# A change to a kernel

A Trainium2 kernel in raw Bass. Each change is traced through the code before it is run; then its result is given, and at the end why.

## The inputs

The reference program's inputs, by name, type and shape:

~~~text
L0_attn_x: float32 [2, 1024, 256]
L0_attn_W_K: float32 [16, 128, 256]
L0_attn_W_Q: float32 [16, 128, 256]
L0_attn_W_V: float32 [16, 128, 256]
L0_attn_W_O: float32 [256, 2048]
L0_ffn_router_weight: float32 [32, 256]
L0_ffn_e_score_correction_bias: float32 [32]
L0_ffn_gate_proj: float32 [32, 128, 256]
L0_ffn_up_proj: float32 [32, 128, 256]
L0_ffn_down_proj: float32 [32, 256, 128]
L0_ffn_shared_gate: float32 [256, 256]
L0_ffn_shared_up: float32 [256, 256]
L0_ffn_shared_down: float32 [256, 256]
~~~

## The kernel

This version passes the check below. Parts that the changes do not touch are left out, as marked.

~~~python
import concourse.bass as bass
import numpy as np
from concourse import mybir
from contextlib import ExitStack
F32 = mybir.dt.float32
F32R = mybir.dt.float32r
BF16 = mybir.dt.bfloat16
ALU = mybir.AluOpType
ACT = mybir.ActivationFunctionType
AX = mybir.AxisListType
P = 128
B, S, D = 2, 1024, 256
H, DH = 16, 128
E, I, SI = 32, 128, 256
G, TOPG, TOPK = 8, 4, 8
SCALE = 2.5
EPS = 1e-5
MASKED = 1.0e30
NEVER = -3.0e38
ND = D // P
NT = S // P
NQ = 512
NC = S // NQ
BC = NQ // P
PAIRS = H // 2
EX = E + SI // I
PAIR = """
# ... lines 28 to 32 left out
START = """
# ... lines 34 to 36 left out
MIDDLE = """
# ... lines 38 to 43 left out
ROUTE = """
# ... lines 45 to 50 left out
LAST = """
# ... lines 52 to 56 left out
def items(order):
    return [(w[0], *(int(i) for i in w[1:].split(".")), *([0] * ("." not in w))) for w in order.split()]
PROJ = [(1, "q", 0), (1, "k", 0), (1, "q", 1), (1, "k", 1),
        (0, "q", 0), (0, "k", 0), (0, "q", 1), (0, "k", 1)] + [(None, "v", n) for n in range(NT // 2)]
NX = len(PROJ)
X_OWN = 4
WARM = 52
ROWS = 2 * NT
TRS = 2 * (BC + NT)
BANKED = TRS + 2 * 2 * NC
NP = B * PAIRS
STATS, APPLY = 2 * BC + 1, BC + 4
TILES = 96
PT = TILES // 2
WORD = 16
BIG = 16384.0
GU = 2 * ND * I
RING, WC = 8, 2 * GU
PRE, WITH_PRE = 6, 5
PRE_LAST = EX - PRE * WITH_PRE
NEWTON = range(NC, B * NC + 2)
NS = B * NT
NTASK = NS + B * PT
LEAD, DEALT_BEHIND = 4, (26, 34, 42, 50)
NSH = SI // I
TAIL = 36
COMBINE = NT + PT + 6
LAST_ROUTED = NT + B * PT - 1
BY_DVE = 5
BY_PE = NT - BY_DVE
ADDS = NT * TOPK + BY_DVE * TOPK
YQ, XQ, GATHERS = 4, 4, 60
SCATTER_FROM, GATHER_FROM = 15, 15 + NT * TOPK // 2
def dealt():
    shared = [("s", 0, i) for i in range(NT)]
    result = shared[:LEAD]
    del shared[:LEAD]
    for u in range(B * PT):
        result.append(("m", *divmod(u, PT)))
        if u in DEALT_BEHIND:
            result.append(shared.pop(0))
    return result + shared + [("s", 1, i) for i in range(NT)]
TASKS = dealt()
def is_rows(g):
    return g < NTASK and TASKS[g][0] == "m"
def routed_at(u):
    return TASKS.index(("m", *divmod(u, PT)))
def step_items(n):
    result = [("A", n + 2, 0)] * (n + 2 < NTASK) + [("E", n + 4, 0)] * is_rows(n + 4)
    return result + [("B", n + 1, 0)] * (n + 1 < NTASK) + [("C", n, 0)]
# ... lines 107 to 113 left out
        step = step_items(n)
# ... lines 115 to 120 left out
def tail_items():
    result, late = [], [("F", 1, k * NT + t) for k in range(TOPK) for t in range(BY_DVE)]
    for n in range(TAIL, NTASK):
        if n >= LAST_ROUTED:
            result += late[:BY_DVE]
            del late[:BY_DVE]
        result += step_items(n)
        if n >= COMBINE and 2 * (n - COMBINE) < NT * TOPK:
            result += [("F", 0, 2 * (n - COMBINE)), ("F", 0, 2 * (n - COMBINE) + 1)]
        if n > LAST_ROUTED:
            result += [("D", t, n - LAST_ROUTED - 1) for t in range(BY_DVE, NT)]
    return result + late + [("S", t, 0) for t in range(BY_DVE, NT)]
def woven(order, extra):
    result = list(order)
    for n, item in reversed(list(enumerate(extra))):
        result.insert((n + 1) * len(order) // (len(extra) + 1), item)
    return result
START, PAIR, MIDDLE = items(START), items(PAIR), items(MIDDLE)
ROUTE, LAST = items(ROUTE), items(LAST) + after_attention()
SLOTS = woven(PAIR, [("G", 0, n) for n in range(10)] + [("K", 0, 0), ("Q", 0, 0)])
DISPATCH = woven(PAIR, [("K", 0, n) for n in range(1, 7)] + [("J", 0, 0), ("Z", 0, 0)]
                 + [("K", 0, n) for n in range(7, 19)])
def flat(t):
    return t[:, :, :].rearrange("p a b -> p (a b)")
def walk(order):
    count = {"TW": 0, "V": 0, "XYLMQJZ": 0}
    for kind, k, n in order:
        group = next((g for g in count if kind in g), None)
        yield kind, k, n, count.get(group)
        if group:
            count[group] += 1
def count_of(order, what):
    return next(m for *item, m in walk(order) if tuple(item) == what)
def t_count(k, n):
    return [0, BC, BC + NT, 2 * BC + NT][k] + n
def uses(order):
    return sum(kind in "XYLMQJZ" for kind, _, _ in order)
def runs():
    result, x_before = [], uses(START)
    for first, end, order in [(0, PAIRS - 1, PAIR), (PAIRS - 1, PAIRS, MIDDLE), (PAIRS, PAIRS + 1, ROUTE),
                              (PAIRS + 1, PAIRS + 2, SLOTS), (PAIRS + 2, PAIRS + 3, DISPATCH),
                              (PAIRS + 3, NP - 1, PAIR),
                              (NP - 1, NP, LAST)]:
        result.append((first, end, order, x_before))
        x_before += (end - first) * uses(order)
    return result
RUNS = runs()
X_ROUTE, X_SLOTS, X_DISPATCH, X_LAST = RUNS[2][3], RUNS[3][3], RUNS[4][3], RUNS[-1][3]
def each_pair(engine, pair, unroll_from=NP, loop_to=NP):
    for first, end, order, x_before in RUNS:
        b = first // PAIRS
        if end - first == 1 or first >= unroll_from:
            for p in range(first, end):
                pair(b, p, order, (p - first) * NX + x_before)
        else:
            with engine.Fori(first, min(end, loop_to) if first < loop_to else end) as p:
                pair(b, p, order, (p - first) * NX + x_before)
            for p in range(loop_to, end) if first < loop_to else ():
                pair(b, p, order, (p - first) * NX + x_before)
def pow_count(q):
    return sum(5 if n in NEWTON else 1 for n in range(q))
def apply_count(q):
    return sum(BC if n in NEWTON else APPLY for n in range(q))
def norm_of(order, half):
    return half + B * NC if order in (ROUTE, LAST) else half
def gathered(i):
    return i % NT, i // NT
def scored(k):
    return ((k + 1) // 2) % 2, (k + 1) % 2, k == 3
def width(r):
    return P * (r + 1)
def first_column(r):
    return P if width(r) == NQ + P else 0
def key_cuts(r):
    cut = NQ - first_column(r)
    return [(0, min(cut, max(width(r), 2 * P)))] + [(cut, width(r))] * (width(r) > cut)
def layer(nc, x, w_a, w_b, w_o, router, bias, experts, out):
    with ExitStack() as ctx:
        build(nc, ctx, x, w_a, w_b, w_o, router, bias, experts, out)
def build(nc, ctx, x, w_a, w_b, w_o, router, bias, experts, out):
    def sb(name, shape, dt=F32, until=ctx):
        return until.enter_context(nc.sbuf_tensor(name, shape, dt))
    def sem(name):
        return ctx.enter_context(nc.semaphore("s_" + name))
    ws = nc.dram_tensor("ws", [EX, P, 2 * GU], F32, kind="Internal").ap()
    xs = [nc.dram_tensor(f"xs_{b}", [TILES * P, D], F32, kind="Internal").ap() for b in range(B)]
    acc = sb("acc", [P, B * NT, D])
    xT_hi = sb("xT_hi", [P, ND, B * S], F32R)
    xT_lo = sb("xT_lo", [P, ND, B * S], F32R)
    ident, later_keys = sb("ident", [P, P]), sb("later_keys", [P, S], BF16)
    zero, neg_half = sb("zero", [P, 1]), sb("neg_half", [P, 1])
    xn = sb("xn", [P, NT, D])
    stats, mv = sb("stats", [P, 2, BC, 6]), sb("mv", [P, 2, BC, 2])
    var, inv = sb("var", [P, 2, BC]), sb("inv", [P, 2, BC])
    tmp, tmp2, scale = sb("tmp", [P, 2, BC]), sb("tmp2", [P, 2, BC]), sb("scale", [P, 2, BC])
    raw_a, a_hi, a_lo = sb("raw_a", [P, 1024]), sb("a_hi", [P, 1024], F32R), sb("a_lo", [P, 1024], F32R)
    raw_b = sb("raw_b", [P, 512])
    neg_max = sb("neg_max", [P, NT])
    row_sum, inv_sum = sb("row_sum", [P, NC, BC]), sb("inv_sum", [P, NC, BC])
    rw, bias_bc = sb("router_w", [P, ND, E]), sb("bias_bc", [P, E])
    rw_hi, rw_lo = sb("router_hi", [P, ND, E], F32R), sb("router_lo", [P, ND, E], F32R)
    earlier = sb("earlier", [P, G, G])
    score, biased = sb("score", [P, NT, E]), sb("biased", [P, NT, E])
    pair_a, pair_b, group = sb("pair_a", [P, NT, G]), sb("pair_b", [P, NT, G]), sb("group", [P, NT, G])
    rank, kept = sb("rank", [P, NT, G]), sb("kept", [P, NT, G])
    best, taken = sb("best", [P, NT, 8]), sb("taken", [P, NT, E])
    total, inv_total = sb("total", [P, NT]), sb("inv_total", [P, NT])
    coeff = sb("coeff", [P, NT, E])
    below, thr = sb("below", [P, E, E], BF16), sb("thr", [P, NT])
    tri, ones = sb("tri", [P, P], BF16), sb("ones", [P, P], BF16)
    chosen, seen = sb("chosen", [P, NT, E], BF16), sb("seen", [P, NT + 1, E], BF16)
    slots = [sb(f"slots{b}", [P, NT, TOPK], mybir.dt.int32) for b in range(B)]
    ck = [sb(f"ck{b}", [P, NT, TOPK]) for b in range(B)]
    tiles, base, end = sb("tiles", [P, E]), sb("base", [P, E]), sb("end", [P, E])
    number, owner = sb("number", [1, TILES]), sb("owner", [1, TILES])
    number_int = owner[:, :].bitcast(mybir.dt.int32)
    need = [sb(f"need{b}", [1, TOPK], mybir.dt.int32) for b in range(B)]
    owners = [sb(f"owners{b}", [1, TILES // WORD], mybir.dt.int32) for b in range(B)]
    bit, gain = sb("bit", [1, TILES]), sb("gain", [1, TILES])
    bits = sb("bits", [1, TILES // WORD])
    ends = [sb(f"ends{b}", [1, E], mybir.dt.int32) for b in range(B)]
    expT_b1, counts_b1 = raw_a[0:E, :], raw_b[:, 0:(NT + 1) * E]
    with ExitStack() as attention:
        prob = [sb(f"prob{c}", [P, BC, NQ * (c + 1)], F32, attention) for c in range(NC)]
        pT_hi = [sb(f"pT_hi{n}", [P, NQ], F32R, attention) for n in range(3)]
        pT_lo = [sb(f"pT_lo{n}", [P, NQ], F32R, attention) for n in range(3)]
        split_to = [sb(f"split_to{n}", [P, 2 * GU], F32R, attention) for n in range(2)]
        raw = [sb(f"raw{n}", [P, GU], F32, attention) for n in range(2)]
        sb("above_raw", [P, 1312], F32, attention)
        v_hi = [sb(f"v_hi{a}", [P, NT, DH], F32R, attention) for a in range(2)]
        v_lo = [sb(f"v_lo{a}", [P, NT, DH], F32R, attention) for a in range(2)]
        v_raw = sb("v_raw", [P, NT, DH], F32, attention)
        q_hi = [sb(f"q_hi{a}", [P, S], F32R, attention) for a in range(2)]
        q_lo = [sb(f"q_lo{a}", [P, S], F32R, attention) for a in range(2)]
        k_hi = [sb(f"k_hi{a}", [P, S], F32R, attention) for a in range(2)]
        k_lo = [sb(f"k_lo{a}", [P, S], F32R, attention) for a in range(2)]
        b_hi, b_lo = [sb(w, [P, 512], F32R, attention) for w in ("b_hi", "b_lo")]
        raw_o = sb("raw_o", [P, 2, D], F32, attention)
        o_hi = [sb(f"o_hi{a}", [P, D], F32R, attention) for a in range(2)]
        o_lo = [sb(f"o_lo{a}", [P, D], F32R, attention) for a in range(2)]
        pL_hi, pL_lo = [sb(w, [P, 2 * P], F32R, attention) for w in ("pL_hi", "pL_lo")]
        z_hi, z_lo = [sb(w, [P, NQ], F32R, attention) for w in ("z_hi", "z_lo")]
    with ExitStack() as routing:
        sb("below_split", [P, 6 * S + 6 * NQ], F32, routing)
        room_b0 = [sb(f"room{n}", [P, S], F32, routing) for n in range(3)]
        counts_b0 = sb("counts", [P, (NT + 1) * E], F32, routing)
        expT_b0 = sb("expT", [E, S], F32, routing)
    ring_cols = sb("ring", [P, RING * WC], F32R)
    above_ring = sb("above_ring", [P, 4 * D])
    shared_gu = [sb(f"shared_gu{n}", [P, 2 * GU], F32R)[:, :] for n in range(NSH)]
    shared_down = [sb(f"shared_down{n}", [P, D])[:, :] for n in range(NSH)]
    down_cols = sb("ring_down", [P, RING * D])
    ring_down = [down_cols[:, n * D:(n + 1) * D] for n in range(RING)]
    ring = [ring_cols[:, n * WC:(n + 1) * WC] for n in range(RING)]
    later = sb("later", [P, 4 * D])
    with ExitStack() as routing:
        room_b1 = [sb(f"late_room{n}", [P, S], F32, routing) for n in range(3)]
    yg = [sb(f"yg{n}", [P, D])[:, :] for n in range(24)]
    yg += [t[:, d, n * D:(n + 1) * D].bitcast(F32) for t in (xT_hi, xT_lo) for d in range(ND) for n in range(S // D)]
    yg += [t[:, n * D:(n + 1) * D] for t, count in ((later, 4), (above_ring, 4), (raw_a, 4)) for n in range(count)]
    yg += [xn[:, t, :] for t in range(NT)]
    xq = [sb(f"xq{n}", [P, 4, D])[:, :, :] for n in range(XQ)]
# ... lines 283 to 288 left out
    rank_parts = [[rooms[b][1][:, n * NQ:(n + 1) * NQ].rearrange("p (t g h) -> p t g h", g=G, h=G)
                   for n in range(2)] for b in range(B)]
    expT, counts = [expT_b0[:, :], expT_b1], [counts_b0[:, :], counts_b1]
    thr_int = slots[0][:, 0, 0:NT]
    sheet = [rooms[0][1][:, 0:P + 96], raw_b[:, 288:512]]
# ... lines 294 to 296 left out
    ps_s = [ctx.enter_context(nc.psum_tensor(f"ps_s{n}", [P, S], F32)) for n in range(2)]
    ps_t = [ctx.enter_context(nc.psum_tensor(f"ps_t{n}", [P, NQ], F32)) for n in range(2)]
    ps_z = ctx.enter_context(nc.psum_tensor("ps_z", [P, NQ], F32))
    ps_x = ctx.enter_context(nc.psum_tensor("ps_x", [P, NQ], F32))
# ... lines 301 to 304 left out
    ps_y = [ps_t[1][:, :], ps_z[:, :]]
    s_const, s_load = sem("const"), [sem(f"load{n}") for n in range(B * NT // 2)]
    s_in, s_router = sem("in"), sem("router")
    s_raw_a, s_raw_b = sem("raw_a"), sem("raw_b")
# ... lines 309 to 321 left out
    s_raw, s_pre = [sem(f"raw{n}") for n in range(2)], sem("pre_split")
    s_ws = [sem(f"ws{n}") for n in range(2)]
    s_ring, s_w = [sem(f"ring{n}") for n in range(RING)], sem("weights")
    s_xq, s_xT, s_xs_hi, s_xs_lo = [sem(f"xq{n}") for n in range(XQ)], sem("xT"), sem("xs_hi"), sem("xs_lo")
    s_gu, s_silu, s_h = sem("gu"), sem("silu"), sem("h")
# ... lines 327 to 336 left out
    CONSTS = 23 + WORD
    X_SCORES = [X0 + x_before + count_of(order, ("M", b, 0)) + 1
                for b, (order, x_before) in enumerate([(ROUTE, X_ROUTE), (LAST, X_LAST)])]
    X_RANKS = [X0 + x_before + count_of(order, ("Q", b, 0)) + 1
               for b, (order, x_before) in enumerate([(SLOTS, X_SLOTS), (LAST, X_LAST)])]
    X_NEED = [X0 + x_before + count_of(order, ("Z", b, 0)) + 1
              for b, (order, x_before) in enumerate([(DISPATCH, X_DISPATCH), (LAST, X_LAST)])]
    X_TOKENS = X0 + X_LAST + count_of(LAST, ("Y", 2 * NC - 1, ND - 1)) + 1
    def done(g):
        what, b, i = TASKS[g]
        return (s_y, 2 * (b * PT + i) + 2) if what == "m" else (s_y_shared, b * NT + i + 1)
    def y_done(b, t):
        return b * TILES + t
    def load_x(engine, n):
        b, t = divmod(2 * n, NT)
        engine.dma_start(acc[:, 2 * n:2 * n + 2, :],
                         x[b, t * P:(t + 2) * P, :].rearrange("(t p) d -> p t d", p=P))\
            .then_inc(s_load[n], 16)
    block = ctx.enter_context(nc.Block())
    @block.sync
    def _(sp):
# ... lines 358 to 361 left out
        for n in range(2):
            sp.dma_start(raw[n][:, 0:GU], experts[n][:, 0:GU]).then_inc(s_raw[n], 16)
            sp.sem_inc(s_ws[n], WS0)
        sp.wait_ge(s_const, CONSTS)
        def store_split(e, p, k, last):
            sp.wait_ge(s_pre, p * PRE + k + 1)
            sp.dma_start(ws[e], split_to[k % 2][:, 0:2 * GU].bitcast(F32)).then_inc(s_ws[k % 2], 16)
            if not last:
                sp.dma_start(raw[k % 2][:, 0:GU], experts[e + 2][:, 0:GU]).then_inc(s_raw[k % 2], 16)
        def pair(p, now, then, count, fill):
            sp.wait_ge(s_a, 2 * (p + 1))
            if then is not None:
                sp.dma_start(raw_a[:, :], w_a[then]).then_inc(s_raw_a, 16)
            if count:
                store_split(p * PRE, p, 0, False)
            sp.wait_ge(s_o[1], p + O0)
            sp.dma_start(raw_o[:, 1, :], w_o[now * 2 + 1]).then_inc(s_raw_o[1], 16)
            for k in range(1, min(count, 3)):
                store_split(p * PRE + k, p, k, count < PRE and k >= count - 2)
            sp.wait_ge(s_b, p + 1)
            if then is not None:
                sp.dma_start(raw_b[:, :], w_b[then]).then_inc(s_raw_b, 16)
            sp.wait_ge(s_o[0], p + 1)
            if then is not None:
                sp.dma_start(raw_o[:, 0, :], w_o[then * 2]).then_inc(s_raw_o[0], 16)
            for k in range(3, count):
                store_split(p * PRE + k, p, k, count < PRE and k >= count - 2)
            if fill:
                for rows in xs:
                    to = rows.rearrange("(i t p) d -> i p t d", i=PAIRS, p=P)[now]
                    sp.dma_start(to, flat(taken).unsqueeze(1).to_broadcast([P, TILES // PAIRS, D]))\
                        .then_inc(s_zeroed, 16)
        with sp.Fori(0, WITH_PRE) as i:
            pair(i, i, i + 1, PRE, True)
        for p in range(WITH_PRE, PAIRS):
            pair(p, p, (p + 1) % PAIRS, PRE_LAST * (p == WITH_PRE), True)
        with sp.Fori(0, PAIRS - 1) as i:
            pair(PAIRS + i, i, i + 1, 0, False)
        pair(NP - 1, PAIRS - 1, None, 0, False)
        def relay(b, place):
            sp.wait_ge(s_ring[place % RING if b == 0 else (-1 - place) % RING],
                       32 * (place // RING + (1 if b == 0 else E // RING)))
            sp.sem_inc(s_w, 1)
        def load(slot, which):
            sp.dma_start(ring[slot].bitcast(F32), ws[which]).then_inc(s_ring[slot], 16)
            sp.dma_start(ring_down[slot], experts[which][:, GU:]).then_inc(s_ring[slot], 16)
        def until_done(b, e):
            until = sp.value_load(ends[b][0:1, e:e + 1], min_val=0, max_val=TILES)
            sp.wait_ge(s_y, until + y_done(b, 0))
        sp.wait_ge(s_tables, 1)
        for n in range(NSH):
            sp.dma_start(shared_gu[n].bitcast(F32), ws[E + n]).then_inc(s_shared, 16)
            sp.dma_start(shared_down[n], experts[E + n][:, GU:]).then_inc(s_shared, 16)
        sp.wait_ge(s_pv, PV0 + NP * TRS)
        for e in range(E):
            if e >= RING:
                until_done(0, e - RING)
            load(e % RING, e)
            if e > 0:
                relay(0, e - 1)
        relay(0, E - 1)
        for place in range(RING, E):
            if place == RING:
                sp.wait_ge(s_tables, 2)
            until_done(1, E - 1 - (place - RING))
            load((-1 - place) % RING, E - 1 - place)
            if place > RING:
                relay(1, place - 1)
        relay(1, E - 1)
        for n in range(B * NT // 2):
            b, t = divmod(2 * n, NT)
            sp.wait_ge(s_acc, (NT * TOPK - NT + t + 2) if b == 0 else
                       ADDS - BY_DVE + t + 2 if t + 2 <= BY_DVE else ADDS + t + 2 - BY_DVE)
            sp.dma_start(out[b, t * P:(t + 2) * P, :].rearrange("(t p) d -> p t d", p=P),
                         acc[:, 2 * n:2 * n + 2, :]).then_inc(s_out[b], 16)
        for b in range(B):
            sp.wait_ge(s_out[b], 16 * NT // 2)
        for n in range(YQ):
            sp.wait_ge(s_ys[n], YS0 + 16 * B * PT // 2 // YQ)
    @block.gpsimd
    def _(pool):
        pool.memset(ident[:, :], 0.0).then_inc(s_const, 1)
        pool.memset(neg_half[:, :], -0.5).then_inc(s_const, 1)
        pool.memset(zero[:, :], 0.0).then_inc(s_const, 1)
        pool.memset(later_keys[:, :], 0.0).then_inc(s_const, 1)
        pool.wait_ge(s_const, 4)
        pool.affine_select(out=ident[:, :], in_=ident[:, :], compare_op=ALU.not_equal, fill=1.0,
                           base=0, pattern=[[-1, P]], channel_multiplier=1).then_inc(s_const, 1)
        diagonal_keys = later_keys[:, S - P:]
        pool.affine_select(out=diagonal_keys, in_=diagonal_keys, compare_op=ALU.is_ge, fill=MASKED,
                           base=0, pattern=[[-1, P]], channel_multiplier=1).then_inc(s_const, 1)
        pool.sem_inc(s_o[1], O0)
        for signal in s_ys:
            pool.sem_inc(signal, YS0)
        def split(hi, lo, src, count, done):
            pool.tensor_tensor(hi, src, zero[:, 0:1].to_broadcast([P, src.shape[-1]]),
                               ALU.add).then_inc(s_pool, 1)
            pool.wait_ge(s_pool, count + 1)
            pool.tensor_tensor(lo, src, hi.bitcast(F32), ALU.subtract).then_inc(done, 1)
        def power(q):
            pool.wait_ge(s_stats, (q + 1) * STATS)
            k, own = q % 2, pow_count(q)
            pool.tensor_tensor(inv[:, k, :], var[:, k, :],
                               neg_half[:, 0:1].to_broadcast([P, BC]), ALU.pow).then_inc(s_pow, 1)
            if q not in NEWTON:
                return
# ... lines 468 to 476 left out
        def split_a(count):
            for part in range(2):
                at = slice(part * 512, (part + 1) * 512)
                split(a_hi[:, at], a_lo[:, at], raw_a[:, at], count + part, s_a)
# ... lines 481 to 515 left out
        def split_v1(p, count, x_before):
            pool.wait_ge(s_x_free, x_before + X0)
            pool.wait_ge(s_pv, PV0 + p * TRS)
            split(flat(v_hi[1]), flat(v_lo[1]), flat(v_raw), count, s_v1)
        def split_o1(p, count):
            pool.wait_ge(s_raw_o[1], 16 * p + 16)
            pool.wait_ge(s_bank, p * BANKED + 1)
            split(o_hi[1][:, :], o_lo[1][:, :], raw_o[:, 1, :], count, s_o[1])
        def pre_split(p, k, count):
            pool.wait_ge(s_raw[k % 2], 16 * (PRE // 2 * p + k // 2) + 16)
            pool.wait_ge(s_ws[k % 2], 16 * (PRE // 2 * p + k // 2) + WS0)
            split(split_to[k % 2][:, 0:GU], split_to[k % 2][:, GU:2 * GU], raw[k % 2][:, 0:GU], count, s_pre)
        def scatter(b, i):
            t, k = divmod(i, TOPK)
            pool.indirect_dma_start(
                xs[b], bass.IndirectOffsetOnAxis(ap=slots[b][:, t, k:k + 1], axis=0),
                xn[:, t, :], None).then_inc(s_xs[b], 16)
        def paced_scatters(p, values, done):
            for n, v in enumerate(values):
                pool.wait_ge(s_pv, PV0 + p * TRS + v)
                scatter(0, (p - PAIRS - 3) * 16 + done + n)
        def pair(b, p, order, x_before):
# ... lines 538 to 557 left out
            n += 2
            for k in range(1, min(own, 3)):
                pre_split(p, k, n)
                n += 1
# ... lines 562 to 586 left out
        def behind_task(g):
            pool.wait_ge(*done(g))
        def gather(b, i):
            t, k = gathered(i)
            n = (b * NT * TOPK + i) % GATHERS
            pool.indirect_dma_start(
                yg[n], None, xs[b],
                bass.IndirectOffsetOnAxis(ap=slots[b][:, t, k:k + 1], axis=0)).then_inc(s_yg[n], 16)
        pool.wait_ge(s_slots, 2)
# ... lines 596 to 599 left out
        for b in range(B):
            pool.wait_ge(s_x_free, X_NEED[b])
            for k in range(TOPK):
                quad = pool.value_load(need[b][0:1, k:k + 1], min_val=0, max_val=TILES * P - 1) >> 9
                for n in range(YQ):
                    stored = ((quad + (YQ - n)) >> 2) + b * PT // 2 // YQ
# ... lines 606 to 615 left out
    def _(pe):
# ... lines 617 to 620 left out
        def three(to, w_hi, w_lo, m_hi, m_lo, start, stop, joins=False):
            pe.matmul(to, w_hi, m_hi, start=start, stop=False, skip_group_check=joins)
            pe.matmul(to, w_hi, m_lo, start=False, stop=False, skip_group_check=joins)
            return pe.matmul(to, w_lo, m_hi, start=False, stop=stop, skip_group_check=joins)
        def transpose_xn(q, d, bank):
            for t in range(BC):
                pe.wait_ge(s_apply, apply_count(q + 1) - BC + t + 1)
                last = pe.transpose(bank[:, t * P:(t + 1) * P],
                                    xn[:, q % NC * BC + t, d * P:(d + 1) * P], ident[:, :])
            last.then_inc(s_x, 1)
# ... lines 631 to 654 left out
        def scores(a, r, row, x_need):
            pe.wait_ge(s_max, row + MAX0 - 1)
            pe.wait_ge(s_x_free, x_need + X0)
            q = slice(r * P, (r + 1) * P)
            for k0, k1 in key_cuts(r):
                to = ps_s[r % 2][:, first_column(r) + k0:first_column(r) + k1]
                last = three(to, q_hi[a][:, q], q_lo[a][:, q], k_hi[a][:, k0:k1],
                             k_lo[a][:, k0:k1], True, True)
            last.then_inc(s_scores, 1)
        def transpose(c, n, bank, use, rows):
            pe.wait_ge(s_bank_free, use + BANK0 - 1)
            pe.wait_ge(s_exp, rows + EXP0)
            for j in range(max(n - c * BC, 0), BC):
                last = pe.transpose(bank[:, j * P:(j + 1) * P], prob[c][:, j, n * P:(n + 1) * P],
                                    ident[:, :])
            last.then_inc(s_bank, 1)
        def times_v(a, c, n, t, t_use):
            pe.wait_ge(s_bank_free, t_use + BANK0 + 1)
            diag = max(n - c * BC, 0)
            if diag == BC - 1:
                m_hi, m_lo, q0 = pL_hi[:, :], pL_lo[:, :], (BC - 2) * P
            else:
                q0 = diag * P
                m_hi, m_lo = pT_hi[t % 3][:, q0:], pT_lo[t % 3][:, q0:]
            three(ps_z[:, q0:], v_hi[a][:, n, :], v_lo[a][:, n, :], m_hi, m_lo, n == 0,
                  n == (c + 1) * BC - 1).then_inc(s_pv, 1)
        def project_out(a, n, bank, use, chunk, weights):
            pe.wait_ge(s_bank_free, use + BANK0 - 1)
            pe.wait_ge(s_z_lo, chunk)
            pe.wait_ge(s_o[a], weights)
            for j in range(2):
                q = slice((2 * n + j) * P, (2 * n + j + 1) * P)
                last = three(bank[:, j * D:(j + 1) * D], z_hi[:, q], z_lo[:, q],
                             o_hi[a][:, :], o_lo[a][:, :], True, True)
            last.then_inc(s_bank, 1)
# ... lines 690 to 706 left out
        def logits(b, c, to):
            at = slice(b * S + c * NQ, b * S + (c + 1) * NQ)
            for d in range(ND):
                last = three(to[0:E, :], rw_hi[:, d, :], rw_lo[:, d, :], xT_hi[:, d, at],
                             xT_lo[:, d, at], d == 0, d == ND - 1)
            last.then_inc(s_x, 1)
        def transpose_scores(to, b):
            for t in range(NT):
                last = pe.transpose(to[:, t * E:(t + 1) * E], expT[b][:, t * P:(t + 1) * P],
                                    ident[0:E, 0:E])
            last.then_inc(s_x, 1)
        def count_ranks(b):
            pe.wait_ge(s_seen, b + 1)
            pe.matmul(ps_x[:, 0:NT * E], ones[:, :], seen[:, 0:NT, :].rearrange("p t e -> p (t e)"),
                      start=True, stop=False)
            pe.matmul(ps_x[:, 0:NT * E], tri[:, :], flat(chosen), start=False, stop=True)
            pe.matmul(ps_x[:, NT * E:(NT + 1) * E], ones[:, :], seen[:, NT, :],
                      start=True, stop=True).then_inc(s_x, 1)
        def turn(to, t, rows):
            pe.transpose(to, t, ident[0:rows, 0:rows]).then_inc(s_x, 1)
        weights, downs, at_tile = {}, {}, {}
        def expert(b, j):
            w, n = divmod(j, WORD)
            if n == 0:
                word = pe.value_load(owners[b][0:1, w:w + 1], min_val=0, max_val=2 ** (WORD + 4) - 1)
                at_tile["word"], at_tile["expert"] = word, pe.snap(word & (E - 1))
            else:
                at_tile["expert"] = pe.snap(at_tile["expert"] + (at_tile["growth"] & 1), min_val=0,
                                            max_val=E - 1)
            at_tile["growth"] = at_tile["word"] >> (5 + n)
            return at_tile["expert"]
        def gate_up(g):
# ... lines 739 to 749 left out
            else:
                if i == 0:
                    pe.wait_ge(s_tables, b + 1)
                first, second = expert(b, 2 * i), expert(b, 2 * i + 1)
                at = [e & (RING - 1) if b == 0 else (e & (RING - 1)) * -1 + (RING - 1) for e in (first, second)]
                weights[g] = [ring_cols[:, bass.ds(a * WC, WC)] for a in at]
                downs[g] = [down_cols[:, bass.ds(a * D, D)] for a in at]
                pe.wait_ge(s_w, second + (1 if b == 0 else 1 + E - RING))
                pe.wait_ge(s_xs_lo, b * PT + i + 1)
                cuts = [[slice((j * ND + d) * P, (j * ND + d + 1) * P) for d in range(ND)] for j in range(2)]
                rows = [[(xs_hi[i % 2][:, c], xs_lo[i % 2][:, c]) for c in cut] for cut in cuts]
            for j in range(2):
                hi, lo = [weights[g][j][:, at:at + GU].rearrange("p (m d i) -> p d m i", m=2, d=ND)
                          for at in (0, GU)]
                to = ps_gu[g % 2][:, j * 2 * I:(j + 1) * 2 * I].rearrange("p (m i) -> p m i", m=2)
                for d in range(ND):
                    last = three(to, *rows[j][d], hi[:, d], lo[:, d], d == 0, d == ND - 1)
            last.then_inc(s_gu, 1)
        def transpose_rows(g):
            _, b, i = TASKS[g]
            u = b * PT + i
            if u % 2 == 0:
                pe.wait_ge(s_xq[u // 2 % XQ], 16 * (u // 2 // XQ) + 16)
            for j in range(2):
                for d in range(ND):
                    at = (j * ND + d) * P
                    last = pe.transpose(ps_xT[u % 2][:, at:at + P],
                                        xq[u // 2 % XQ][:, u % 2 * 2 + j, d * P:(d + 1) * P], ident[:, :])
            last.then_inc(s_xT, 1)
        def transpose_h(g):
            if g == 0:
                pe.wait_ge(s_bank_free, BANK0 + NP * BANKED)
            else:
                pe.wait_ge(s_hT_out, g)
            pe.wait_ge(s_h, g + 1)
            for j in range(2):
                last = pe.transpose(ps_hT[:, j * I:(j + 1) * I], h[g % 2][:, j * I:(j + 1) * I], ident[:, :])
            last.then_inc(s_hT, 1)
# ... lines 788 to 809 left out
        def moe(kind, g):
            if kind == "A":
                gate_up(g)
            elif kind == "B":
                transpose_h(g)
            elif kind == "C":
                down(g)
            elif kind == "E":
                transpose_rows(g)
# ... lines 819 to 859 left out
        def add_gathered(t, k):
            j, i = k * BY_PE + t - BY_DVE, NT * TOPK + k * NT + t
            if j == 0:
                pe.wait_ge(s_xs_lo, B * PT)
            pe.wait_ge(s_diagonal, j + 1)
            pe.wait_ge(s_yg[i % GATHERS], 16 * (i // GATHERS) + 16)
            pe.matmul(ps_sum[t - BY_DVE], diagonal[:, j % 8, :], yg[i % GATHERS], start=k == 0,
                      stop=k == TOPK - 1).then_inc(s_sum, 1)
# ... lines 868 to 873 left out
    def _(act):
# ... lines 875 to 879 left out
        def xn_high(half, d, bank, use):
            act.wait_ge(s_x, use + 1)
            act.activation(xT_hi[:, d, half * NQ:(half + 1) * NQ], bank[:, :],
                           ACT.Copy).then_inc(s_x_hi, 1)
# ... lines 884 to 897 left out
        def exponentials(r, row):
            act.wait_ge(s_max, row + MAX0 + 1)
            c, j = r // BC, r % BC
            to = prob[c][:, j, 0:width(r)]
            act.activation(to, to, ACT.Exp, scale=-1.0, bias=neg_max[:, r:r + 1],
                           accum_out=row_sum[:, c, j:j + 1]).then_inc(s_exp, 1)
# ... lines 904 to 919 left out
        def load_rows(q):
            b, i = divmod(q, PT // 2)
            if i == 0:
                act.wait_ge(s_xs[b], 16 * NT * TOPK)
            act.dma_start(xq[q % XQ], xs[b][i * NQ:(i + 1) * NQ, :].rearrange("(t p) d -> p t d", p=P))\
                .then_inc(s_xq[q % XQ], 16)
        def rows_due(u):
            q = u // 2 + XQ
            if u % 2 == 0 or q >= B * PT // 2 or PT // 2 <= q < PT // 2 + XQ - 2:
                return []
            return range(PT // 2, q + 1) if q == PT // 2 + XQ - 2 else [q]
        def store_rows(q):
            b, i = divmod(q, PT // 2)
            act.wait_ge(s_y_out, 2 * q + 2)
            act.dma_start(xs[b][i * NQ:(i + 1) * NQ, :].rearrange("(t p) d -> p t d", p=P),
                          yq[q % YQ].rearrange("p (t d) -> p t d", d=D)).then_inc(s_ys[q % YQ], 16)
# ... lines 936 to 976 left out
        def pair(_, p, order, x_before):
            for kind, k, n, m in walk(order):
# ... lines 979 to 989 left out
                elif kind == "Q":
                    act.wait_ge(s_x, x_before + m + 1)
                    act.activation(counts[k], ps_x[:, 0:(NT + 1) * E], ACT.Copy).then_inc(s_x_hi, 1)
                elif kind == "J":
                    act.wait_ge(s_x, x_before + m + 1)
# ... lines 995 to 1013 left out
    def _(dve):
# ... lines 1015 to 1017 left out
        def norm(q, stage):
# ... lines 1019 to 1021 left out
            if stage < 2:
# ... lines 1023 to 1025 left out
                if stage == 1:
# ... lines 1027 to 1029 left out
                    dve.wait_ge(s_stats, own + 2 * BC)
                    dve.tensor_scalar(var[:, k, :], mv[:, k, :, 1], EPS, None,
                                      ALU.add).then_inc(s_stats, 1)
                return
# ... lines 1034 to 1052 left out
        def xn_low(half, d, bank, use):
            at = slice(half * NQ, (half + 1) * NQ)
            dve.wait_ge(s_x_hi, use + 1)
            dve.tensor_tensor(xT_lo[:, d, at], bank[:, :], xT_hi[:, d, at].bitcast(F32),
                              ALU.subtract).then_inc(s_x_free, 1)
# ... lines 1058 to 1074 left out
        def maximum(r, row):
            dve.wait_ge(s_scores, row + 1)
            dve.sem_inc(s_row, 1)
            first = first_column(r)
            dve.tensor_tensor_reduce(prob[r // BC][:, r % BC, 0:width(r)],
                                     ps_s[r % 2][:, first:first + width(r)],
                                     later_keys[:, S - width(r):], 1.0, -NEVER, ALU.add, ALU.min,
                                     neg_max[:, r:r + 1]).then_inc(s_max, 1)
        def attend(kind, k, n, m, b, p):
# ... lines 1084 to 1113 left out
        def step(*instructions):
            nonlocal routed
            for instruction in instructions:
                instruction.then_inc(s_route, 1)
            routed += len(instructions)
        def ready():
            dve.wait_ge(s_route, routed)
        m4 = biased[:, :, :].rearrange("p t (g k) -> p t g k", k=E // G)
        def route(b, stage):
            if stage > 0:
                ready()
            if stage == 0:
                dve.wait_ge(s_x_free, X_SCORES[b])
                step(dve.tensor_tensor(biased[:, :, :], score[:, :, :],
                                       bias_bc[:, :].unsqueeze(1).to_broadcast([P, NT, E]), ALU.add))
            elif stage == 1:
# ... lines 1130 to 1157 left out
            elif stage == 5:
                step(dve.reduce_sum(rank[:, :, :], rank_parts[b][0], AX.X))
                ready()
                step(dve.tensor_scalar(kept[:, :, :], rank[:, :, :], TOPG - 0.5, None, ALU.is_lt))
                ready()
                step(dve.tensor_tensor(m4, m4, kept[:, :, :].unsqueeze(3)
                                       .to_broadcast([P, NT, G, E // G]), ALU.mult))
            elif stage == 6:
                step(dve.tensor_scalar(biased[:, :, :], biased[:, :, :], 0.0, None, ALU.add))
                ready()
                step(*[dve.max(best[:, t, :], biased[:, t, :]) for t in range(NT)])
            elif stage == 7:
                step(*[dve.match_replace(taken[:, t, :], best[:, t, :], biased[:, t, :], NEVER)
                       for t in range(NT)])
            elif stage == 8:
                step(dve.tensor_scalar(chosen[:, :, :], taken[:, :, :], NEVER, None, ALU.is_equal))
                ready()
                step(dve.tensor_tensor(taken[:, :, :], chosen[:, :, :], score[:, :, :], ALU.mult))
                ready()
                step(dve.reduce_sum(total[:, :], taken[:, :, :], AX.X))
            elif stage == 9:
                step(dve.tensor_scalar(total[:, :], total[:, :], 1e-20, None, ALU.add))
                ready()
                step(dve.reciprocal(inv_total[:, :], total[:, :]))
                ready()
                step(dve.tensor_scalar(inv_total[:, :], inv_total[:, :], SCALE, None, ALU.mult))
                ready()
                step(dve.tensor_tensor(coeff[:, :, :], taken[:, :, :],
                                       inv_total[:, :].unsqueeze(2).to_broadcast([P, NT, E]), ALU.mult))
        def dispatch(b, stage):
            ready()
            room = rooms[b]
            rank_of = counts[b][:, 0:NT * E].rearrange("p (t e) -> p t e", e=E)
            key = room[2][:, 0:NT * E].rearrange("p (t e) -> p t e", e=E)
            wide = [r.rearrange("p (a e) -> p a e", e=E) for r in room]
            if stage == 0:
                for t in range(NT):
                    ready()
                    add = dve.tensor_tensor(seen[:, t + 1, :], seen[:, t, :], chosen[:, t, :], ALU.add)
                    if t < NT - 1:
                        step(add)
                add.then_inc(s_seen, 1)
            elif stage == 1:
                over = room[0][:, 0:E * NT].rearrange("p (e j) -> p e j", j=NT)
                dve.wait_ge(s_x_free, X_RANKS[b])
                step(dve.reduce_sum(tiles[:, :], over, AX.X))
            elif stage == 2:
                step(dve.tensor_tensor(wide[1], below[:, :, :] if b == 0 else below[:, :, :].rearrange("p a e -> p e a"),
                                       tiles[:, :].unsqueeze(1).to_broadcast([P, E, E]), ALU.mult))
            elif stage == 3:
                step(dve.reduce_sum(base[:, :], wide[1], AX.X))
                ready()
                step(dve.tensor_tensor(end[:, :], base[:, :], tiles[:, :], ALU.add))
            elif stage == 4:
                step(dve.scalar_tensor_tensor(key, base[:, :].unsqueeze(1).to_broadcast([P, NT, E]),
                                              float(P), rank_of, ALU.mult, ALU.add))
                step(dve.tensor_copy(ends[b][:, :], end[0:1, :]))
            elif stage == 5:
                step(dve.tensor_scalar(key, key, -1.0, BIG, ALU.mult, ALU.add))
                ready()
                step(dve.tensor_tensor(key, key, chosen[:, :, :], ALU.mult))
            elif stage == 6:
                step(*[dve.max(best[:, t, :], key[:, t, :]) for t in range(NT)])
                ready()
                dve.tensor_scalar(slots[b][:, :, :], best[:, :, :], -1.0, BIG,
                                  ALU.mult, ALU.add).then_inc(s_slots, 1)
            elif stage < 13:
                half = (stage - 7) // 3
                t = slice(half * NT // 2, (half + 1) * NT // 2)
                shape = [P, NT // 2, TOPK, E]
                same, part = [r.rearrange("p (t k e) -> p t k e", k=TOPK, e=E) for r in room[0:2]]
                if stage % 3 == 1:
                    step(dve.tensor_tensor(same, key[:, t, :].unsqueeze(2).to_broadcast(shape),
                                           best[:, t, :].unsqueeze(3).to_broadcast(shape), ALU.is_equal))
                elif stage % 3 == 2:
                    step(dve.tensor_tensor(part, same, coeff[:, t, :].unsqueeze(2).to_broadcast(shape),
                                           ALU.mult))
                else:
                    step(dve.reduce_sum(ck[b][:, t, :], part, AX.X))
            else:
                third = (stage - 13) // 2
                j = slice(third * E, (third + 1) * E)
                done = room[third % 2][0:1, :].rearrange("p (j e) -> p j e", e=E)
                if stage % 2:
                    step(dve.tensor_tensor(done, end[0:1, :].unsqueeze(1).to_broadcast([1, E, E]),
                                           number[0:1, j].unsqueeze(2).to_broadcast([1, E, E]), ALU.is_le))
                else:
                    step(dve.reduce_sum(owner[0:1, j], done, AX.X))
                if stage == 18:
                    ready()
                    step(dve.tensor_scalar(owner[:, :], owner[:, :], E - 1.0, None, ALU.min))
                    ready()
                    step(dve.tensor_tensor(gain[:, 1:], owner[:, 1:], owner[:, 0:TILES - 1], ALU.subtract))
                    ready()
                    step(dve.tensor_tensor(gain[:, 1:], gain[:, 1:], bit[:, 1:], ALU.mult))
                    ready()
                    step(dve.reduce_sum(bits[:, :], gain[:, :].rearrange("p (w i) -> p w i", i=WORD), AX.X))
                    ready()
# ... lines 1256 to 1259 left out
        def last_write(b, t, signal, count):
            if (b, t) in written:
                dve.wait_ge(*written[b, t])
            written[b, t] = signal, count
# ... lines 1264 to 1285 left out
        def combine(b, i):
            t, k = gathered(i)
            at = b * NT * TOPK + i
            dve.wait_ge(s_yg[at % GATHERS], 16 * (at // GATHERS) + 16)
            last_write(b, t, s_acc, at + 1 if b == 0 else NT * TOPK + k * BY_DVE + t + 1)
            to = acc[:, b * NT + t, :]
            dve.scalar_tensor_tensor(to, yg[at % GATHERS], ck[b][:, t, k:k + 1], to,
                                     ALU.mult, ALU.add).then_inc(s_acc, 1)
# ... lines 1294 to 1306 left out
        def pair(b, p, order, x_before):
            for kind, k, n, m in walk(order):
# ... lines 1309 to 1319 left out
                elif kind == "L":
                    dve.wait_ge(s_x_hi, x_before + m + 1)
                    part = expT[k][:, n * NQ:(n + 1) * NQ]
                    dve.tensor_scalar(part, part, 1.0, None, ALU.add).then_inc(s_x_free, 1)
                elif kind == "M":
                    dve.wait_ge(s_x_hi, x_before + m + 1)
# ... lines 1326 to 1330 left out
                elif kind == "Q":
                    dve.wait_ge(s_x_hi, x_before + m + 1)
                    dve.tensor_tensor(rooms[k][0][:, 0:E * NT].rearrange("p (e j) -> p e j", j=NT),
                                      counts[k][:, NT * E:].unsqueeze(2).to_broadcast([P, E, NT]),
                                      thr[:, :].unsqueeze(1).to_broadcast([P, E, NT]),
                                      ALU.is_gt).then_inc(s_x_free, 1)
                elif kind == "J":
                    dve.wait_ge(s_x_hi, x_before + m + 1)
                    dve.tensor_reduce(worst[k], worst_by[k], AX.X, ALU.min).then_inc(s_x_free, 1)
                elif kind == "Z":
                    dve.wait_ge(s_x_hi, x_before + m + 1)
                    step(dve.tensor_reduce(worst_of[k], worst_row[k].rearrange("p (t k) -> p k t", k=TOPK),
                                           AX.X, ALU.min))
                    ready()
                    dve.tensor_scalar(need[k][:, :], worst_of[k], -1.0, BIG,
# ... lines 1346 to 1361 left out
def kernel(**inputs):
    import concourse.bacc as bacc
    from concourse.bass_utils import run_bass_kernel_spmd
    def by_chunk(w):
        w = np.swapaxes(w, -1, -2)
        w = w.reshape(*w.shape[:-2], ND, P, w.shape[-1])
        return np.swapaxes(w, -3, -2)
# ... lines 1369 to 1374 left out
    def shared(w):
        return w.reshape(SI // I, I, D)
# ... lines 1377 to 1380 left out
    arrays = {
# ... lines 1382 to 1386 left out
        "bias": a["L0_ffn_e_score_correction_bias"],
        "experts": np.concatenate([gate.reshape(EX, P, ND * I), up.reshape(EX, P, ND * I), down],
                                  axis=2),
    }
    arrays = {f"{k}_dram": np.ascontiguousarray(v) for k, v in arrays.items()}
    nc = bacc.Bacc("TRN2", target_bir_lowering=False, num_devices=1)
    args = [nc.dram_tensor(k, v.shape, mybir.dt.from_np(v.dtype), kind="ExternalInput").ap()
            for k, v in arrays.items()]
    out = nc.dram_tensor("out_dram", (B, S, D), F32, kind="ExternalOutput").ap()
# ... lines 1396 to 1399 left out
~~~

## The check

Each version is built for the chip and then run in the instruction-level simulator with its race detector on. The run must end, and the outputs must be finite and agree with the reference within bounds. A version can fail by a data race, a semaphore race, a deadlock, NaN or inf, wrong values, a read of memory that it has not written, or a refusal by the build. The simulator fills memory that was never written with NaN and refuses most reads of bytes that still belong to an earlier tile.

## Change 1, to the kernel above

~~~diff
--- before.py
+++ after.py
@@ -225,7 +225,7 @@
     rank, kept = sb("rank", [P, NT, G]), sb("kept", [P, NT, G])
     best, taken = sb("best", [P, NT, 8]), sb("taken", [P, NT, E])
     total, inv_total = sb("total", [P, NT]), sb("inv_total", [P, NT])
-    coeff = sb("coeff", [P, NT, E])
+    coeff = biased
     below, thr = sb("below", [P, E, E], BF16), sb("thr", [P, NT])
     tri, ones = sb("tri", [P, P], BF16), sb("ones", [P, P], BF16)
     chosen, seen = sb("chosen", [P, NT, E], BF16), sb("seen", [P, NT + 1, E], BF16)
@@ -239,6 +239,7 @@
     bit, gain = sb("bit", [1, TILES]), sb("gain", [1, TILES])
     bits = sb("bits", [1, TILES // WORD])
     ends = [sb(f"ends{b}", [1, E], mybir.dt.int32) for b in range(B)]
+    called = [sb(f"called{b}", [1, E], mybir.dt.int32) for b in range(B)]
     expT_b1, counts_b1 = raw_a[0:E, :], raw_b[:, 0:(NT + 1) * E]
     with ExitStack() as attention:
         prob = [sb(f"prob{c}", [P, BC, NQ * (c + 1)], F32, attention) for c in range(NC)]
@@ -402,9 +403,11 @@
             sp.wait_ge(s_ring[place % RING if b == 0 else (-1 - place) % RING],
                        32 * (place // RING + (1 if b == 0 else E // RING)))
             sp.sem_inc(s_w, 1)
-        def load(slot, which):
-            sp.dma_start(ring[slot].bitcast(F32), ws[which]).then_inc(s_ring[slot], 16)
-            sp.dma_start(ring_down[slot], experts[which][:, GU:]).then_inc(s_ring[slot], 16)
+        def load(slot, which, wanted):
+            sp.dma_start(ring[slot].bitcast(F32), ws[which], cond=wanted).then_inc(s_ring[slot], 16)
+            sp.dma_start(ring_down[slot], experts[which][:, GU:], cond=wanted).then_inc(s_ring[slot], 16)
+        def has_tokens(b, e):
+            return sp.value_load(called[b][0:1, e:e + 1], min_val=0, max_val=1)
         def until_done(b, e):
             until = sp.value_load(ends[b][0:1, e:e + 1], min_val=0, max_val=TILES)
             sp.wait_ge(s_y, until + y_done(b, 0))
@@ -414,17 +417,19 @@
             sp.dma_start(shared_down[n], experts[E + n][:, GU:]).then_inc(s_shared, 16)
         sp.wait_ge(s_pv, PV0 + NP * TRS)
         for e in range(E):
+            wanted = has_tokens(0, e) if e < E - RING else None
             if e >= RING:
                 until_done(0, e - RING)
-            load(e % RING, e)
+            load(e % RING, e, wanted)
             if e > 0:
                 relay(0, e - 1)
         relay(0, E - 1)
         for place in range(RING, E):
             if place == RING:
                 sp.wait_ge(s_tables, 2)
+            wanted = has_tokens(1, E - 1 - place)
             until_done(1, E - 1 - (place - RING))
-            load((-1 - place) % RING, E - 1 - place)
+            load((-1 - place) % RING, E - 1 - place, wanted)
             if place > RING:
                 relay(1, place - 1)
         relay(1, E - 1)
@@ -1212,6 +1217,7 @@
                 step(dve.scalar_tensor_tensor(key, base[:, :].unsqueeze(1).to_broadcast([P, NT, E]),
                                               float(P), rank_of, ALU.mult, ALU.add))
                 step(dve.tensor_copy(ends[b][:, :], end[0:1, :]))
+                step(dve.tensor_scalar(called[b][:, :], counts[b][0:1, NT * E:], 1.0, None, ALU.min))
             elif stage == 5:
                 step(dve.tensor_scalar(key, key, -1.0, BIG, ALU.mult, ALU.add))
                 ready()
~~~

### Trace

1. The diff, hunk by hunk.
- Hunk 1: `coeff` loses its own SBUF tensor and becomes a second name for `biased` ([P, NT, E] fp32).
- Hunk 2: new SBUF tensors `called0`, `called1`, [1, E] int32.
- Hunk 3: both DMAs of `load` take `cond=wanted`; new `has_tokens` does an SP `value_load` of `called[b]`. Touches `ring`, `ring_down`, `s_ring`.
- Hunk 4: batch 0 loads are conditional for e < 24 and unconditional for e = 24..31; batch 1 loads are all conditional.
- Hunk 5: a DVE `tensor_scalar` in dispatch stage 4 writes `called[b]` from `counts[b]` and adds one increment of `s_route`.

2. Alias, write-after-read inside one batch. Does the write of `coeff` overtake a read of `biased`? The last printed reads are `dve.max(best[:, t, :], biased[:, t, :])` in stage 6 and `match_replace(..., biased[:, t, :], NEVER)` in stage 7, all passed to `step`. The write is the last instruction of stage 9, behind `if stage > 0: ready()` and three further `ready()` calls. Its inputs are `taken` and `inv_total`, so it is not in place. The wait `dve.wait_ge(s_route, routed)` closes this.

3. Alias, lifetime of `coeff`. It is read only in `dispatch`, where `stage % 3 == 2` in 7..12, that is stages 8 and 11. These are the items ("K", 0, 8) and ("K", 0, 11) of DISPATCH, pair p = PAIRS + 2 = 10. Route for batch 0 runs in ROUTE, p = 8. Between p = 8 and p = 10 no printed line writes `biased` or `m4`. The next writer is `route(1, 0)`, which waits on `X_SCORES[1]`, a count taken in LAST, p = 15. So the values for batch 0 are consumed into `ck[0]` five pairs earlier in the DVE stream.

4. Is that later write ordered by a semaphore? Stage 0 of `route` has no `ready()` of its own, only `dve.wait_ge(s_x_free, X_SCORES[b])`. The reads of stages 8 and 11 carry `step` increments, and stages 9 and 12 begin with the `ready()` at the top of `dispatch`. The DVE sequencer therefore has seen both reads complete before it issues anything later, the batch 1 write of `biased` included. For batch 1 nothing printed writes `biased` after stage 9. Stages 1 to 4 of `route` are left out; they precede stage 9. The alias holds.

5. Layout shift. Removing `coeff` frees 8 × 32 × 4 = 1024 bytes per partition; `called` adds 2 × 128 bytes. All of these are allocated before the `attention` scope, so `prob`, `room`, `ring` and the pads `above_raw` and `below_split` all start from one base and move down together by about 768 bytes. Their relative overlays are unchanged, and the total shrinks.

6. The new DVE instruction. Input `counts[b][0:1, 256:288]` is fp32 in SBUF on partition 0, output is int32 [1, 32] on partition 0, one tensor input and an immediate. The fp32 to int32 conversion is of exact values 0 and 1. `counts[k]` is written by ACT at "Q" (`then_inc(s_x_hi, 1)`), and the DVE waits `s_x_hi >= x_before + m + 1` at its own "Q", which comes before stage 1 (`X_RANKS`) and so before stage 4. Columns 256..287 hold `ones.T @ seen[:, NT, :]`, the token total per expert, so `min(count, 1)` is 1 exactly for experts with tokens. Neighbours in stage 4 write `key` and `ends[b]` and only read `counts`; no bytes are shared in conflict. The increment goes through `step`, which raises `routed`, so later `ready()` thresholds follow.

7. For b = 1, `counts_b1` is `raw_b[:, 0:288]`; `sheet[1]` is `raw_b[:, 288:512]`, disjoint. The stage 4 neighbour reads `rank_of`, columns 0..255 of the same tensor, and SP issues no further `raw_b` load since the last pair has `then` None. For b = 0 the `counts` bytes lie under the ring region, whose loads wait for `s_pv >= PV0 + NP * TRS`, far after p = 10.

8. SP reads of `called`. Is `called[0]` written before `has_tokens(0, 0)`? SP first passes `sp.wait_ge(s_tables, 1)`. For b = 1, `has_tokens(1, 23)` at place 8 stands after `sp.wait_ge(s_tables, 2)`. The increment of `s_tables` is in left-out lines. What is printed: PE waits `s_tables >= b + 1` and then loads `owners[b]`, which derives from `bits` of stage 18, and the left-out lines follow that stage's last `ready()`. That `ready()` counts the stage 4 write of `called[b]`. All 32 entries are written in one instruction; indices read are 0..23 in both batches.

9. Which loads may be skipped? Batch 0: expert e goes to slot e % 8. Batch 1: place 8 loads expert 23 into slot (-9) % 8 = 7, place 20 expert 11 into slot 3, place 31 expert 0 into slot 0. Places 0..7 of batch 1 are never reloaded: they reuse experts 31..24 in slots 7..0, and `wanted = None` for e ≥ 24 keeps those loads unconditional. This closes the case of an expert empty in batch 0 but needed in batch 1.

10. Can PE read a skipped slot? `owner[j]` counts the experts with `end <= j`, capped at 31. An empty expert has `end == base`, so no tile inside the used range is assigned to it. Tiles beyond the used range get index 31. In batch 0 that is expert 31, loaded unconditionally. In batch 1 index 31 is place 31, slot 31 & 7 = 7 mapped to 7 − 7 = 0, expert 0, which may be skipped. Slot 0 then still holds an earlier expert under the name `ring`, at the least expert 24, so the read is of written finite data. Those padding rows are never named in `slots`, so no gather takes them.

11. Semaphore counts. `relay(0, 0)` waits `s_ring[0] >= 32`, `relay(0, 9)` waits `s_ring[1] >= 64`, `relay(0, 31)` waits `s_ring[7] >= 128`, `relay(1, 8)` waits `s_ring[7] >= 160`, `relay(1, 31)` waits `s_ring[0] >= 32 × 7 = 224`. Each assumes 32 per load. If a DMA with false `cond` dropped its increment, SP would hang at that relay. The Trainium skill does not say what a conditional DMA does with its semaphore. The case arises only for an empty expert: 1024 × 8 = 8192 picks over 32 experts average 256 each, so an empty one needs a strongly skewed bias, and the input values are not printed. With every flag 1 the counts equal those above. Slot reuse is still guarded by `until_done`, unchanged.

12. Registers. SP gains 24 + 24 value loads next to the 24 + 24 of `until_done`. Each `wanted` is used by two DMAs directly after and is live across at most one `until_done`, so at most two such values are live at once.

13. Weighing. No printed line gives a certain fault. The possible ones, in order of meeting: the build rejecting `cond` or its `None` form, which the printed lines cannot settle; then a hang at `relay` if an expert is empty and the skipped DMA posts nothing. The riskiest new access is SP's `value_load` of `called[b]`, closed by `sp.wait_ge(s_tables, 1)` and `sp.wait_ge(s_tables, 2)`; the alias is closed by the `ready()` heading stage 12. The version is expected to pass.

Verdict before the run: it passes the check (chance of passing: 77 in 100).

### Result

The version read memory that it had not written, or went out of bounds.

~~~text
RuntimeError: Attempt to read data for sbuf tensor ring (id: 113) accessed memory that's potentially conflicting with
  - prob1 (line 202, 
~~~

## Trying a fix

The message, cut after `prob1 (line 202,`, says that a read of `ring` met bytes that still belong to `prob1`, which lies there during attention. Only `load` writes the ring, and batch 0 may now skip its first loads. Step 10 gives an empty expert no tile, but `expert` adds only `growth & 1` per tile, and a gain of 2 would carry into the next bit. So every expert likely owns a tile, through left-out values of `thr`. An empty expert below 8 is then read from a slot never loaded. The line that set this off is `wanted = has_tokens(0, e) if e < E - RING else None`. A repair that leaves PE's reads as they are must fill each slot once. Later skips, batch 1 included, leave older weights for rows no gather names, so beside the last `RING` loads of batch 0, which stay unconditional, only the first `RING` loads need be unconditional.

~~~diff
--- before.py
+++ after.py
@@ -418,5 +418,5 @@
         sp.wait_ge(s_pv, PV0 + NP * TRS)
         for e in range(E):
-            wanted = has_tokens(0, e) if e < E - RING else None
+            wanted = has_tokens(0, e) if RING <= e < E - RING else None
             if e >= RING:
                 until_done(0, e - RING)
~~~

Each of the 8 slots of `ring` and `ring_down` is written before its first use, so a tile of an empty expert reads finite weights. `relay` still needs 32 per load; reaching the failing read through `s_w` suggests that a skipped DMA posts its increments. No space or count changes. The remaining risk is a race reported on a slot whose skipped load left older weights, or a different source of the message. Chance of passing: 85 in 100.

The patched version passed the check.

The pass confirms that an unwritten first slot caused the refusal; it was not run on a chip. It does not show that any load still conditional was skipped. That a skipped load lets `relay` proceed in the simulator follows from the failing run, where PE passed its wait on `s_w` before the refused read. The pass does not show which expert was empty; that each owns a tile rests on left-out values of `thr`. The patch cures the refused read and adds no wait. It gives up skipping for experts 0..7 in batch 0 and keeps the other conditional loads.

## Why change 1 failed

The check refuses most reads of bytes that still belong to an earlier tile. `ring` reuses the bytes of the closed `attention` scope; at 4096 bytes a slot, slots 2 to 5 lie on `prob1`. Before the change the unconditional `load(e % RING, e)` wrote every slot first; with a false `wanted` for e below 8 the slot stays unwritten, and PE still reads it. Likely only the checker objects: an empty expert has no row in `slots`, so no gather takes that tile's output (not run on a chip). If so, the patch changes no gathered value.

The trace in hindsight. Step 10 went wrong: "An empty expert has `end == base`, so no tile inside the used range is assigned to it." It assumed `tiles` is 0 for an empty expert without the values of `thr` being printed, and it read `owner` as PE's index. Step 8 named the load of `owners[b]`, but no step followed the decoding in `expert`. Step 10 then asked what a skipped slot holds only for batch 1, never for the first load, e = 0..7, where step 5 had already noted that `ring` overlays `prob`.

Step 11 set empty experts aside by an average of 256 picks, with the inputs unprinted; the hang it raised at `relay` did not occur in the failing run, which reached the read behind PE's wait on `s_w`. Step 3 likely misplaces the routing of batch 0: the ten ("G", 0, n) items, as many as `route` has stages, are woven into SLOTS, p = 9, so `biased` is likely written there and not at p = 8. That is still before the reads of `coeff` at p = 10, so the alias is not affected.

To carry over. When a load into a buffer becomes conditional, check for the first load of each part what its bytes hold if the load is skipped: bytes never written and bytes that still belong to a tensor of a closed scope both fail this check at most reads through the buffer. Decide whether it is read from the reader's own index arithmetic, not from the table the index is meant to follow.
